# A change to a kernel

A Trainium2 kernel in raw Bass. Each change is traced through the code before it is run; then its result is given, and at the end why.

## The inputs

From the reference program:

~~~python
kernel_name = 'mk_hybrid_d1_jaxref_r4_de6e15'
~~~

The reference program's inputs, by name, type and shape:

~~~text
L0_attn_a_x: float32 [8, 512, 256]
L0_attn_a_ln1_g: float32 [256]
L0_attn_a_ln1_b: float32 [256]
L0_attn_a_ln2_g: float32 [256]
L0_attn_a_ln2_b: float32 [256]
L0_attn_a_rms_w: float32 [256]
L0_attn_a_in_proj_w: float32 [256, 512]
L0_attn_a_conv_w: float32 [256, 4]
L0_attn_a_conv_b: float32 [256]
L0_attn_a_x_proj_w: float32 [256, 96]
L0_attn_a_dt_proj_w: float32 [64, 256]
L0_attn_a_dt_proj_b: float32 [256]
L0_attn_a_A_log: float32 [256, 16]
L0_attn_a_D_param: float32 [256]
L0_attn_a_out_proj_w: float32 [256, 256]
L0_attn_a_ffn_w1: float32 [256, 1024]
L0_attn_a_ffn_b1: float32 [1024]
L0_attn_a_ffn_w2: float32 [1024, 256]
L0_attn_a_ffn_b2: float32 [256]
L0_attn_b_w_att_val: float32 [16, 16, 16]
L0_attn_b_wv_w: float32 [256, 256]
L0_attn_b_wv_b: float32 [256]
L0_attn_b_out_w: float32 [256, 256]
L0_attn_b_out_b: float32 [256]
L0_ffn_wf: float32 [256, 256]
L0_ffn_uf: float32 [256, 256]
L0_ffn_bf: float32 [256]
L0_ffn_wi: float32 [256, 256]
L0_ffn_ui: float32 [256, 256]
L0_ffn_bi: float32 [256]
L0_ffn_wc: float32 [256, 256]
L0_ffn_uc: float32 [256, 256]
L0_ffn_bc: float32 [256]
L0_ffn_wo: float32 [256, 256]
L0_ffn_uo: float32 [256, 256]
L0_ffn_bo: float32 [256]
L0_ffn_in_c: float32 [256]
~~~

## The kernel

This version passes the check below. Parts that the changes do not touch are left out, as marked.

~~~python
import numpy as np
import concourse.bass as bass
from concourse import mybir
from contextlib import ExitStack
F32 = mybir.dt.float32
BF16 = mybir.dt.bfloat16
ALU = mybir.AluOpType
ACT = mybir.ActivationFunctionType
AXIS = mybir.AxisListType
P = 128
D = 256
NB, L = 8, 512
NT = L // P
NF = D // P
NS = 16
SG = 4
# ... lines 17 to 22 left out
NH, HD = 16, 16
HU = NH // 2
# ... lines 25 to 32 left out
ATT_ROWS = ["wv_b", "out_b", "bo"]
NUNIT = 16
UNITS = [(f, q, jj) for f in range(NF) for q in range(2) for jj in range(4)]
POOL_HC = [u for u, (f, q, jj) in enumerate(UNITS) if jj == 0 and q == 1]
QK_ROWS = {"q": [(0,), (0,), (0, 1), (1, 2)], "k": [(0, 1, 2), (0, 1), (0,)]}
NROW = 6 * HD
# ... lines 39 to 120 left out
def build(nc, t_in, out):
    ctx = ExitStack()
    with ctx:
        sem = lambda name: ctx.enter_context(nc.semaphore(name))
# ... lines 125 to 133 left out
        part_dram = [dram(f"parts{i}", (2, NF, 3, HD, HU, L), BF16) for i in range(2)]
# ... lines 135 to 137 left out
        def place(stack, name, *shape, dt=F32):
# ... lines 139 to 141 left out
            if len(shape) > 1:
                names = " ".join(f"d{i}" for i in range(len(shape)))
                v = v.rearrange(f"p ({names}) -> p {names}", **{f"d{i}": s for i, s in enumerate(shape)})
# ... lines 145 to 147 left out
        feat = lambda v: v.rearrange("p (f t) -> p f t", f=NF)
# ... lines 149 to 173 left out
        relu = [feat(v)[:, i, :] for v in (K0, G0, G1, G2) for i in range(2)]
# ... lines 175 to 194 left out
        on, oT = sb2("on", NT, HU * HD), sb2("oT", NF, L)
# ... lines 196 to 198 left out
        H0, H1, H2, H3 = (sb2(f"second{i}", NT * D) for i in range(4))
        A0, A1 = (sb2(f"attend{i}", NT * D) for i in range(2))
# ... lines 201 to 203 left out
        att_rows, cuo = sb2("att_rows", len(ATT_ROWS), D), sb2("cuo", NT, D)
        x2 = [sb2(f"x2_{i}", NT, D) for i in range(3)]
        xs = [sb2(f"xs{i}", NT, D) for i in range(2)]
        xw = [sb2(f"xw{i}", NT, D) for i in range(2)]
        A2 = sb2("attend2", NT * D)
# ... lines 209 to 211 left out
        qp = [sb3(f"qp{i}", HU, L, dt=BF16) for i in range(3)]
        kp = [sb3(f"kp{i}", HU, L, dt=BF16) for i in range(3)]
        parts = [sb3(f"parts_sb{i}", 3, NF, L, dt=BF16) for i in range(2)]
# ... lines 215 to 237 left out
        set_gate, cuo_pe, cuo_ok = sem("set_gate"), sem("cuo_pe"), sem("cuo_ok")
        c2_init, x2_in, xwo_in = sem("c2_init"), [sem(f"x2_in{i}") for i in range(2)], [sem(f"xwo_in{i}") for i in range(2)]
        xc2_ok, th2_ok, x2_ok, a_var, a_rstd, xa_ok, x2b_ok = (sem(n) for n in ("xc2_ok", "th2_ok", "x2_ok", "a_var", "a_rstd", "xa_ok", "x2b_ok"))
        m2_pe, m2_act, m2_dve, cast_ok, sub_ok, v_ok = (sem(n) for n in ("m2_pe", "m2_act", "m2_dve", "cast_ok", "sub_ok", "v_ok"))
        part_sent, qk_in = [sem(f"part_sent{i}") for i in range(4)], [sem(f"qk_in{i}") for i in range(3)]
        set_v, set_k = sem("set_v"), sem("set_k")
# ... lines 244 to 273 left out
        def sp_first(e):
# ... lines 275 to 291 left out
            def bc_load(b, q):
# ... lines 293 to 295 left out
                src = bc_dram[b % 2].rearrange("(c s q g) t -> s q c (g t)", c=2, s=SG, q=2)
                for c in range(2):
                    e.dma_start(bcb[q][:, c].rearrange("p g t -> p (g t)"),
                                src[:, q, c].unsqueeze(0).to_broadcast([EB, SG, 2 * L])).then_inc(bc_in[q], 16)
# ... lines 300 to 366 left out
        def dve_first(e, own):
# ... lines 368 to 376 left out
            def moments(src, st, m):
                for t in range(NT):
                    ins = e.bn_stats(st[:, t, :], src[:, t, :])
# ... lines 380 to 385 left out
            def front_moments(b):
# ... lines 387 to 391 left out
                e.tensor_scalar(f_rs[:, 0, :].unsqueeze(2), f_mv[:, :, 1:2], EPS, None, ALU.add)
                e.tensor_scalar(f_rs[:, 1, :].unsqueeze(2), f_mv[:, :, 1:2], 1.0 + EPS, EPS * EPS, ALU.mult, ALU.add).then_inc(f_var, 1)
            def front_square(b):
                e.wait_ge(sq_ok, b + 1)
                e.tensor_scalar(f_sq, f_sq, 1.0 / D, EPS, ALU.mult, ALU.add).then_inc(f_var, 1)
            def norm_moments(src, which, var):
                moments(src, bg_stats[which], bg_mv[which])
                e.tensor_scalar(bg_neg[which].unsqueeze(2), bg_mv[which][:, :, 0:1], -1.0, None, ALU.mult)
                e.tensor_scalar(bg_rs[which].unsqueeze(2), bg_mv[which][:, :, 1:2], EPS, None, ALU.add).then_inc(var, 1)
            def conv(b, f):
                w = lambda k: conv_half[:, f * TAPS + k:f * TAPS + k + 1]
                cv = feat(mid0)[:, f, :]
# ... lines 404 to 406 left out
                own.up(e.tensor_scalar(cv, xi_pad[:, f, TAPS - 1:], w(TAPS - 1), conv_half[:, 8 + f:9 + f], ALU.mult, ALU.add))
                for k in range(TAPS - 1):
                    e.wait_ge(own.sem, own.n)
                    ins = e.scalar_tensor_tensor(cv, xi_pad[:, f, k:k + L], w(k), cv, ALU.mult, ALU.add)
# ... lines 411 to 413 left out
            def mid_xc(b):
# ... lines 415 to 419 left out
                e.scalar_tensor_tensor(xc[b % 2], dd_out[:, :, 0, :], 1.0, feat(mid0), ALU.add, ALU.mult).then_inc(xc_ok, 1)
            def mid_sz(b):
                e.wait_ge(tanh_ok, 2 * b + 2)
                e.scalar_tensor_tensor(sz[b % 2], dd_out[:, :, 1, :], 1.0, sz[b % 2], ALU.add, ALU.mult).then_inc(sz_ok, 1)
            def mid_soft(b):
                ln, w_ = dd_out[:, :, 0, :], dd_out[:, :, 1, :]
                e.wait_ge(soft_ok, b + 1)
                own.up(e.scalar_tensor_tensor(w_, w_, 1.0, feat(mid0), ALU.subtract, ALU.subtract))
                own.up(e.tensor_tensor(ln, ln, feat(mid1), ALU.add))
                e.wait_ge(own.sem, own.n)
                e.tensor_tensor(ln, ln, w_, ALU.subtract).then_inc(d_ok, 1)
            def scan(b, u):
# ... lines 432 to 436 left out
                for g in range(2):
                    e.wait_ge(dA_ok, 2 * n + g + 1)
                    e.tensor_tensor_scan(to[:, g, :], a[:, g, :], h[:, g, :], 0.0, ALU.mult, ALU.add).then_inc(scan_ok, 1)
# ... lines 440 to 442 left out
            def gated(b, f):
# ... lines 444 to 446 left out
                own.up(e.scalar_tensor_tensor(bank(4), x, col("D", f), bank(4), ALU.mult, ALU.add))
# ... lines 448 to 450 left out
            def back_sum(b):
                e.wait_ge(xh_back_in, 16 * (b + 1))
                for u in range(2):
                    tiles = slice(2 * u, 2 * u + 2)
                    ring_done(e, "out", b, u)
                    e.tensor_tensor(xh_back[:, tiles, :], halves(ring("out", b, u)), xh_back[:, tiles, :], ALU.add).then_inc(r_dve, 1)
# ... lines 457 to 461 left out
            def back_new(b):
                e.wait_ge(xs_ok, b + 1)
                for u in range(2):
                    tiles = slice(2 * u, 2 * u + 2)
                    ring_done(e, "ffn_out", b, u)
                    e.tensor_tensor(x_back[:, tiles, :], halves(ring("ffn_out", b, u)), x_back[:, tiles, :], ALU.add).then_inc(r_dve, 1)
# ... lines 468 to 471 left out
            def gate_in(b):
                ring_out(e, "gi", b, 1)
                for f in range(NF):
                    e.wait_ge(gth_ok, 4 * b + f + 1)
                    e.scalar_tensor_tensor(feat(X1)[:, f, :], feat(X1)[:, f, :], 1.0, ring("gc", b, f), ALU.add, ALU.mult).then_inc(r_dve, 1)
            def gate_state(b):
# ... lines 478 to 481 left out
                for f in range(NF):
                    e.wait_ge(gth_ok, 4 * b + 4)
                    e.scalar_tensor_tensor(c_state[:, f, :], ring("gf", b, f), 1.0, c_state[:, f, :], ALU.add, ALU.mult).then_inc(r_dve, 1)
                ring_out(e, "gf", b, 1)
                e.scalar_tensor_tensor(c_state, c_state, 0.5, feat(X1), ALU.mult, ALU.add).then_inc(c_new, 1)
# ... lines 487 to 521 left out
        def act_first(e, own):
# ... lines 523 to 549 left out
            def front_turned(b):
                for f in range(NF):
                    ring_done(e, "fturn", b, f)
                    e.activation(feat(T1)[:, f, :], ring("fturn", b, f), ACT.Copy, scale=col("rms_w", f)).then_inc(r_act, 1)
# ... lines 554 to 565 left out
            def mid_th(b):
# ... lines 567 to 569 left out
                e.activation(dd_out[:, :, 0, :], feat(mid0), ACT.Tanh).then_inc(tanh_ok, 1)
# ... lines 571 to 578 left out
            def mid_dt(b):
                for f in range(NF):
                    ring_done(e, "dt", b, f)
                    e.activation(feat(mid0)[:, f, :], ring("dt", b, f), ACT.Abs, bias=col("dt_b", f))
                    e.activation(feat(mid1)[:, f, :], ring("dt", b, f), ACT.Relu, bias=col("dt_b", f)).then_inc(r_act, 1)
            def mid_soft(b):
# ... lines 585 to 588 left out
                own.up(e.activation(dd_out[:, :, 1, :], feat(mid0), ACT.Identity, bias=1.0))
# ... lines 590 to 604 left out
            def apply(src, dst, which, done):
                for t in range(NT):
                    ins = e.activation(dst[:, t, :], src[:, t, :], ACT.Identity, scale=bg_rs[which][:, t:t + 1], bias=bg_nb[which][:, t:t + 1])
# ... lines 608 to 613 left out
            def back_turned(b):
                for f in range(NF):
                    ring_done(e, "bturn", b, f)
                    e.activation(feat(K1)[:, f, :], ring("bturn", b, f), ACT.Identity, scale=col("ln2_g", f),
# ... lines 618 to 627 left out
            def gate_turned(b):
                for f in range(NF):
                    ring_done(e, "gturn", b, f)
                    e.activation(feat(X0)[:, f, :], ring("gturn", b, f), ACT.Copy).then_inc(r_act, 1)
# ... lines 632 to 635 left out
            def gate_i(b):
                for f in range(NF):
                    ring_done(e, "gi", b, f)
                    e.activation(feat(X1)[:, f, :], ring("gi", b, f), ACT.Tanh, bias=half_bias[:, 2 + f:3 + f], scale=0.5).then_inc(r_act, 1)
# ... lines 640 to 700 left out
        def pool_first(e, own):
# ... lines 702 to 707 left out
            for f in range(NF):
                e.wait_ge(c_init, 1)
                e.tensor_scalar(c_state[:, f, :], c_state[:, f, :], in_c2[:, f:f + 1], None, ALU.add).then_inc(c_init, 1)
# ... lines 711 to 723 left out
            def front_scale(b):
# ... lines 725 to 727 left out
                e.tensor_tensor(tok(T0), tok(T0), over_tiles(row("ln1_b")), ALU.add).then_inc(h_ok, 1)
                e.wait_ge(h_ok, b + 1)
                e.wait_ge(xn_ok, b + 1)
                e.tensor_tensor(x_front, x_front, tok(T0), ALU.add).then_inc(xh_ok, 1)
# ... lines 732 to 749 left out
            def back_residual(b):
                e.wait_ge(x_back_in, 16 * (b + 1))
                own.up(e.tensor_tensor(x_back, x_back, over_tiles(row("ffn_b2")), ALU.add))
                e.wait_ge(own.sem, own.n)
                ring_out(e, "out", b, 1)
                e.tensor_tensor(x_back, x_back, xh_back, ALU.add).then_inc(xs_ok, 1)
# ... lines 756 to 786 left out
        def pe_first(e):
            e.wait_ge(w_small, 64)
            def turn(src, f, to):
                for t in range(NT):
                    ins = e.transpose(to[:, t * P:(t + 1) * P], src[:, t, f * P:(f + 1) * P], ident)
                return ins
            def product(to, terms):
                for k, (l, r) in enumerate(terms):
# ... lines 795 to 800 left out
            def turned(name, b, src):
                for f in range(NF):
                    ring_free(e, name, b, f)
                    turn(tok(src), f, ring(name, b, f)).then_inc(r_pe, 1)
# ... lines 805 to 807 left out
            def mid_in(b, name, part):
# ... lines 809 to 811 left out
                for f in range(NF):
                    ring_free(e, name, b, f)
                    w = slice(part * D + f * P, part * D + (f + 1) * P)
                    product(ring(name, b, f), [(w_in[:, k, w], feat(T1)[:, k, :]) for k in range(NF)]).then_inc(r_pe, 1)
# ... lines 816 to 843 left out
            def back_first(b, c):
# ... lines 845 to 850 left out
                product(ring(name, b, k), [(w1[:, j, c * P:(c + 1) * P], feat(K1)[:, j, :]) for j in range(NF)]).then_inc(r_pe, 1)
# ... lines 852 to 861 left out
            def gate_xwo(b):
# ... lines 863 to 865 left out
                for u in range(2):
                    ring_free(e, "xwo", b, u)
                    token_product(ring("xwo", b, u), u, feat(X0), wo).then_inc(r_pe, 1)
            def gate_one(b, name, g):
# ... lines 870 to 874 left out
                for f in range(NF):
                    ring_free(e, name, b, f)
                    w = slice(g * D + f * P, g * D + (f + 1) * P)
                    product(ring(name, b, f), [(wx[:, j, w], feat(X0)[:, j, :]) for j in range(NF)]
# ... lines 879 to 889 left out
                    gate_xwo(i - 2)
                    gate_one(i - 2, "gi", 1)
                if mid:
                    mid_in(i + 1, "z", 1)
                if back:
                    back_turn(i - 1)
                if mid:
                    mid_xp(i + 1)
                if s:
                    sums(i, 0)
                if back:
                    for c in range(4):
                        back_first(i - 1, c)
                if mid:
                    mid_dt(i + 1)
                if back:
                    for c in range(4, 8):
                        back_first(i - 1, c)
                if s:
                    sums(i, 1)
                if gate:
                    gate_one(i - 2, "gc", 2)
                if back:
                    back_second(i - 1, 0)
                if s:
                    sums(i, 2)
                if back:
                    back_second(i - 1, 1)
                if gate:
                    gate_one(i - 2, "gf", 0)
                if front_:
                    front(i + 2)
        PLACE, WHO = second_uses()
        misc = lambda name: bank(2 + PLACE[name] % 3)
        def misc_done(e, name):
            e.wait_ge(m2_pe, PLACE[name] + 1)
        def misc_out(e, name):
            k = PLACE[name]
            if WHO[k] == "act":
                e.wait_ge(m2_act, WHO[:k + 1].count("act"))
            else:
                e.wait_ge(m2_dve, WHO[:k + 1].count("dve"))
        def misc_free(e, name):
            k = PLACE[name] - 3
            if k >= 0:
                if WHO[k] == "act":
                    e.wait_ge(m2_act, WHO[:k + 1].count("act"))
                else:
                    e.wait_ge(m2_dve, WHO[:k + 1].count("dve"))
        def scores_at(p, s):
            u, n = (p + 1, 16 + s) if s < 16 else (p + 2, s - 16)
            return (u, n) if 0 <= u < NU else None
        def sp_second(e):
            e.wait_ge(yT_ok, 2 * NB)
            e.wait_ge(xh_sent[(NB - 1) % 4], 16 * ((NB - 1) // 4 + 1))
            e.dma_start(w_v, kn(t_in["w_v"])).then_inc(w_att, 16)
            e.dma_start(att_rows, t_in["att_rows"].partition_broadcast(P)).then_inc(w_att, 16)
            e.dma_start(w_o, kn(t_in["w_o"])).then_inc(w_att, 16)
            e.dma_start(w_q, t_in["w_q"].rearrange("p (f m) -> p f m", f=NF)).then_inc(w_att, 16)
            def x_load(b):
                i = b % 2
                if b >= 2:
                    e.wait_ge(x2_ok, b - 1)
                e.wait_ge(x1_sent[i], 16 * (b // 2 + 1))
                e.dma_start(xs[i], rows_of(x1_dram[b])).then_inc(x2_in[i], 16)
                e.wait_ge(xwo1_sent[i], 16 * (b // 2 + 1))
                e.dma_start(xw[i], rows_of(xwo1_dram[b])).then_inc(xwo_in[i], 16)
            def send(b, n, c):
                i = b % 2
                if b >= 2:
                    for u in (2 * b - 4, 2 * b - 3):
                        e.wait_ge(qk_in[u % 3], 112 * (u // 3 + 1))
                k = 2 if n == 0 else 0
                if c == 0:
                    e.wait_ge(cast_ok, 4 * b + k + 1)
                elif c == 1:
                    e.wait_ge(cast_ok, 4 * b + k + 2)
                else:
                    e.wait_ge(sub_ok, 4 * b + k + 2)
                for f in range(NF):
# ... lines 970 to 980 stand in the diff
                        e.dma_start(dst[block], part_dram[b % 2][n, f, cs[0]:cs[-1] + 1].rearrange("c e h t -> (c e) h t")
                                    ).then_inc(qk_in[s], 16)
                        r = block.stop
            x_load(0)
            x_load(1)
            for p in range(-3, NU + 2):
                b, odd = p // 2, p % 2
                if 0 <= p + 2 < NU:
                    fetch(p + 2)
                if odd and b + 2 < NB:
                    if b + 3 < NB and b + 3 >= 2:
                        x_load(b + 3)
                    for c in range(3):
                        send(b + 2, 1, c)
                if not odd and 0 <= b - 1 < NB:
                    misc_out(e, ("o", b - 1, 1))
                    e.dma_start(rows_of(x3_dram[b - 1]), x2[(b - 1) % 3]).then_inc(x3_sent[(b - 1) % 2], 16)
                if 0 <= p + 1 < NU:
                    u = p + 1
                    e.wait_ge(nm_ok, u + 1)
                    if u >= 2:
                        e.wait_ge(nm_in[(u - 2) % 3], 16 * ((u - 2) // 3 + 1))
                    e.dma_start(max_dram[u % 2].rearrange("c r t -> r c t"), nm_parts[0:NSC]).then_inc(nm_sent, 16)
                    e.wait_ge(nm_sent, 16 * (u + 1))
                    if u >= 3:
                        e.wait_ge(st_pe, NSC * (u - 2))
                    e.dma_start(qp[u % 3][NROW:NROW + 3, :, :],
                                max_dram[u % 2].rearrange("c (h r) t -> c h (r t)", h=HU)).then_inc(nm_in[u % 3], 16)
                if odd and b + 2 < NB:
                    for c in range(3):
                        send(b + 2, 0, c)
                if not odd and 0 <= b - 1 < NB:
                    misc_out(e, ("xwo", b - 1, 1))
                    e.dma_start(rows_of(xwo2_dram[b - 1]), tok(H2)).then_inc(xwo2_sent[(b - 1) % 2], 16)
            e.wait_ge(pv_pe, 8 * NU)
            e.wait_ge(x2_ok, NB)
            for b in range(NB):
                e.wait_ge(x3_sent[b % 2], 16 * (b // 2 + 1))
                e.dma_start(out_x[b], rows_of(x3_dram[b])).then_inc(out_in[b], 16)
                e.wait_ge(xwo2_sent[b % 2], 16 * (b // 2 + 1))
                e.dma_start(out_xwo[b], rows_of(xwo2_dram[b])).then_inc(out_in[b], 16)
            for b in range(NB):
                e.wait_ge(out_ok, b + 1)
                e.dma_start(out[b].rearrange("(t p) d -> p t d", p=P), out_x[b]).then_inc(out_sent[b % 2], 16)
            for i in range(2):
# ... lines 1026 to 1033 stand in the diff
                e.tensor_tensor(cuo[:, 2 * u:2 * u + 2, :], halves(bank(5 + u)), att_rows[:, 2, :].unsqueeze(1).to_broadcast([P, 2, D]),
                                ALU.add).then_inc(cuo_ok, 1)
            for i in range(2):
                e.wait_ge(x1_sent[i], 16 * NB // 2)
                e.wait_ge(xwo1_sent[i], 16 * NB // 2)
            def spread(src, which, var):
                for t in range(NT):
                    ins = e.bn_stats(stats[which][:, t, :], src[:, t, :])
                own.up(ins)
                e.wait_ge(own.sem, own.n)
                for t in range(NT):
                    ins = e.bn_aggr(mv[which][:, t, :], stats[which][:, t, :])
                own.up(ins)
                e.wait_ge(own.sem, own.n)
                e.tensor_scalar(rstd[which].unsqueeze(2), mv[which][:, :, 1:2], EPS, None, ALU.add).then_inc(var, 1)
            def apply(src, dst, which):
                for t in range(NT):
                    ins = e.tensor_scalar(dst[:, t, :], src[:, t, :], mv[which][:, t, 0:1], rstd[which][:, t:t + 1],
                                          ALU.subtract, ALU.mult)
                return ins
            used = Count(max_dve)
            def top(p, s):
                u, n = scores_at(p, s)
                e.wait_ge(max_pe, used.n + 1)
                if n == 0 and u >= 2:
                    e.wait_ge(nm_ok, u - 1)
                used.up(e.tensor_reduce(mx[u % 2][:, n:n + 1], bank(used.n % 2), AXIS.X, ALU.max))
            def minus(u):
                e.wait_ge(max_pe, used.n + 1)
                if u > 0:
                    e.wait_ge(nm_sent, 16 * u)
                used.up(e.tensor_scalar(nm[0:NSC, :], bank(used.n % 2)[0:NSC, 0:P], -1.0, None, ALU.mult))
                e.wait_ge(used.sem, used.n)
                own.up(e.tensor_copy(nm_parts[0:NSC, 0, :], nm[0:NSC, :]))
            def minus_part(u, c):
                e.wait_ge(own.sem, own.n)
                own.up(e.tensor_tensor(nm[0:NSC, :], nm[0:NSC, :], nm_parts[0:NSC, c - 1, :], ALU.subtract))
                e.wait_ge(own.sem, own.n)
                ins = e.tensor_copy(nm_parts[0:NSC, c, :], nm[0:NSC, :])
                if c == 2:
                    ins.then_inc(nm_ok, 1)
                else:
                    own.up(ins)
            def values_out(u, q):
                e.wait_ge(pv_pe, 8 * u + 4 * q + 4)
                if u >= 2 and q == 0:
                    misc_done(e, ("ends", u - 2, 1))
                e.tensor_copy(ot[u % 2][:, q, :], bank(7)).then_inc(ot_ok, 1)
            def divide(u):
                for k in range(2):
                    misc_done(e, ("ends", u, k))
                    p5 = misc(("ends", u, k)).rearrange("p (t h e) -> p t h e", t=2, e=VW)
                    own.up(e.reciprocal(rden[:, 2 * k:2 * k + 2, :].unsqueeze(3), p5[:, :, :, HD:HD + 1]))
                    e.wait_ge(own.sem, own.n)
                    if u > 0:
                        misc_done(e, ("on", u - 1))
                    for t in (2 * k, 2 * k + 1):
                        ins = e.tensor_tensor(on[:, t, :].rearrange("p (h e) -> p h e", e=HD), p5[:, t % 2, :, 0:HD],
                                              rden[:, t, :].unsqueeze(2).to_broadcast([P, HU, HD]), ALU.mult)
                    ins.then_inc(m2_dve, 1)
            def x3_add(b, k):
                if k == 0:
                    e.wait_ge(x2b_ok, b + 1)
                tiles = slice(2 * k, 2 * k + 2)
                misc_done(e, ("o", b, k))
                ins = e.tensor_tensor(x2[b % 3][:, tiles, :], halves(misc(("o", b, k))), x2[b % 3][:, tiles, :], ALU.add)
                ins.then_inc(m2_dve, 1)
            def x3_stats(b):
                misc_out(e, ("o", b, 1))
                spread(x2[b % 3], 1, g_var)
            def x3_apply(b):
                e.wait_ge(g_rstd, b + 1)
# ... lines 1106 to 1111 stand in the diff
            def front_apply(b):
                e.wait_ge(a_rstd, b + 1)
                if b > 0:
# ... lines 1115 to 1121 stand in the diff
                    misc_out(e, ("q", b, 1))
                else:
                    e.wait_ge(sub_ok, 4 * b + (1 if n else 3))
                if c == 0 and b > 0:
                    e.wait_ge(part_sent[2 * n + (b - 1) % 2], 96 * ((b - 1) // 2 + 1))
                e.tensor_copy(parts[n][:, c, :, :], src).then_inc(cast_ok, 1)
            def v_add(b, k):
                if b == 0 and k == 0:
                    e.wait_ge(set_v, 4)
                    e.wait_ge(w_att, 64)
                if b >= 2 and k == 0:
                    e.wait_ge(pv_pe, 8 * (2 * b - 2))
                misc_done(e, ("v", b, k))
                ps = halves(misc(("v", b, k)))
                for t in (2 * k, 2 * k + 1):
                    ins = e.tensor_tensor(v_sb[b % 2][:, t, :, 0:HD], ps[:, t % 2, :].rearrange("p (h e) -> p h e", e=HD),
                                          att_rows[:, 0, :].rearrange("p (h e) -> p h e", e=HD), ALU.add)
                ins.then_inc(m2_dve, 1)
            def gate_p(b):
                misc_out(e, ("gc", b, 1))
                e.scalar_tensor_tensor(H0, H0, 1.0, H3, ALU.add, ALU.mult).then_inc(p2_ok, 1)
            def gate_sum(b):
                misc_out(e, ("gf", b, 1))
                if b == 0:
                    e.wait_ge(c2_init, 1 + NF)
                else:
                    e.wait_ge(c2_new, b)
                own.up(e.scalar_tensor_tensor(feat(H3), feat(H3), 1.0, c_state, ALU.add, ALU.mult))
                e.wait_ge(own.sem, own.n)
                e.wait_ge(p2_ok, b + 1)
                e.scalar_tensor_tensor(c_state, feat(H3), 0.5, feat(H0), ALU.mult, ALU.add).then_inc(c2_new, 1)
            for p in range(-3, NU + 2):
                b, odd = p // 2, p % 2
                end, front, gate = 0 <= p - 1 < NU, odd and b + 2 < NB, 0 <= b - 1 < NB
                for s in range(NSC):
                    if scores_at(p, s):
                        top(p, s)
# ... lines 1159 to 1164 stand in the diff
                    if s == 6 and end:
                        divide(p - 1)
                    if s == 10 and front:
                        cast(b + 2, 1, 0)
                    if s == 12 and not odd and end:
                        x3_add(b - 1, 0)
                    if s == 13 and front:
                        cast(b + 2, 1, 1)
                    if s == 14 and not odd and end:
                        x3_add(b - 1, 1)
# ... lines 1175 to 1180 stand in the diff
                        minus(p + 1)
                    if 0 <= p + 1 < NU and s in (18, 19):
                        minus_part(p + 1, s - 17)
                    if s == 18 and not odd and 0 <= b + 1 < NB:
                        v_add(b + 1, 1)
                    if s == 18 and not odd and gate:
# ... lines 1187 to 1192 stand in the diff
                        gate_p(b - 1)
                    if s == 31 and odd and gate:
                        gate_sum(b - 1)
            for u in range(2):
                e.wait_ge(cuo_pe, 3 + u)
                e.tensor_tensor(cuo[:, 2 * u:2 * u + 2, :], halves(bank(2 + u)), att_rows[:, 2, :].unsqueeze(1).to_broadcast([P, 2, D]),
                                ALU.add).then_inc(cuo_ok, 1)
            def out_sum(b):
                e.wait_ge(out_in[b], 32)
                if b == 0:
                    e.wait_ge(cuo_ok, 4)
                e.tensor_tensor(out_xwo[b], out_xwo[b], cuo, ALU.add).then_inc(out_dve, 1)
            def out_add(b):
                e.wait_ge(out_tanh, b + 1)
                e.tensor_tensor(out_x[b], out_x[b], out_xwo[b], ALU.add).then_inc(out_ok, 1)
            out_sum(0)
            out_sum(1)
            for b in range(NB):
                if b + 2 < NB and (b + 2) % 3 != 2:
                    out_sum(b + 2)
                out_add(b)
        def act_second(e, own):
            for i in range(2):
                e.wait_ge(x1_sent[i], 16 * NB // 2)
                e.wait_ge(xwo1_sent[i], 16 * NB // 2)
            e.wait_ge(c_new, NB)
            def weigh(p, s):
                n = NSC * p + s
                e.wait_ge(st_pe, n + 1)
                if n >= NPW:
                    e.wait_ge(pv_pe, (n - NPW) // 4 + 1)
                e.activation(pw[n % NPW], bank(5 + n % 2), ACT.Exp, scale=HD ** -0.5).then_inc(exp_ok, 1)
            def front_tanh(b):
                e.wait_ge(xc2_ok, b + 1)
                e.activation(xw[b % 2], xw[b % 2], ACT.Tanh).then_inc(th2_ok, 1)
            def front_turned(b):
                if b > 0:
                    misc_done(e, ("v", b - 1, 1))
                    e.wait_ge(sub_ok, 4 * (b - 1) + 1)
                for f in range(NF):
                    misc_done(e, ("turn", b, f))
                    e.activation(feat(A1)[:, f, :], misc(("turn", b, f)), ACT.Copy).then_inc(m2_act, 1)
            def front_q(b):
                if b > 0:
                    e.wait_ge(sub_ok, 4 * (b - 1) + 3)
                for f in range(NF):
                    misc_done(e, ("q", b, f))
                    e.activation(feat(A2)[:, f, :], misc(("q", b, f)), ACT.Copy).then_inc(m2_act, 1)
            def on_out(u):
                misc_done(e, ("on", u))
                if u >= 2:
                    misc_done(e, ("o", u // 2 - 1, 1))
                e.activation(oT[:, u % 2, :], misc(("on", u)), ACT.Copy).then_inc(m2_act, 1)
            def gate_turned(b):
                for f in range(NF):
                    misc_done(e, ("gturn", b, f))
                    e.activation(feat(H1)[:, f, :], misc(("gturn", b, f)), ACT.Copy).then_inc(m2_act, 1)
            def gate_xwo(b):
                if b > 0:
                    e.wait_ge(xwo2_sent[(b - 1) % 2], 16 * ((b - 1) // 2 + 1))
                for k in range(2):
                    misc_done(e, ("xwo", b, k))
                    e.activation(tok(H2)[:, 2 * k:2 * k + 2, :], halves(misc(("xwo", b, k))), ACT.Copy).then_inc(m2_act, 1)
            def gate_act(b, f, name, dst, scale, bias):
                misc_done(e, (name, b, f))
                if name == "gf":
                    e.wait_ge(p2_ok, b + 1)
                if name == "gc" and b > 0:
                    e.wait_ge(c2_new, b)
                e.activation(feat(dst)[:, f, :], misc((name, b, f)), ACT.Tanh, bias=bias(f), scale=scale).then_inc(m2_act, 1)
            bias_i, bias_c, bias_f = lambda f: half_bias[:, 2 + f:3 + f], lambda f: col("bc", f), lambda f: half_bias[:, f:f + 1]
            for p in range(-3, NU + 2):
                b, odd = p // 2, p % 2
                end, front, gate = 0 <= p - 1 < NU, odd and b + 2 < NB, 0 <= b - 1 < NB
                for s in range(NSC):
                    if 0 <= p < NU:
                        weigh(p, s)
                    if s == 0 and front:
                        front_tanh(b + 2)
                    if s == 3 and odd and gate:
                        gate_act(b - 1, 1, "gi", H0, 0.5, bias_i)
                    if s == 8 and front:
                        front_turned(b + 2)
                    if s == 9 and end:
                        on_out(p - 1)
                    if s == 12 and front:
                        front_q(b + 2)
                    if s in (17, 21) and odd and gate:
                        gate_act(b - 1, (s - 17) // 4, "gc", H3, 1.0, bias_c)
                    if s == 22 and not odd and gate:
                        gate_turned(b - 1)
                    if s == 27 and not odd and gate:
                        gate_xwo(b - 1)
                    if s in (26, 30) and odd and gate:
                        gate_act(b - 1, (s - 26) // 4, "gf", H3, 0.5, bias_f)
                    if s == 31 and not odd and gate:
                        gate_act(b - 1, 0, "gi", H0, 0.5, bias_i)
            for b in range(NB):
                if b % 3 == 2:
                    e.wait_ge(out_pool, b // 3 + 1)
                else:
                    e.wait_ge(out_dve, b + 1 - (b + 1) // 3)
                e.activation(out_xwo[b], out_xwo[b], ACT.Tanh).then_inc(out_tanh, 1)
        def pool_second(e, own):
            e.wait_ge(yT_ok, 2 * NB)
            for i in range(2):
                e.memset(v_sb[i], 0.0).then_inc(set_v, 1)
# ... lines 1300 to 1305 stand in the diff
                e.memset(c_state, 0.0).then_inc(c2_init, 1)
                for f in range(NF):
                    e.wait_ge(c2_init, 1)
                    e.tensor_scalar(c_state[:, f, :], c_state[:, f, :], in_c2[:, f:f + 1], None, ALU.add).then_inc(c2_init, 1)
            def power(which, var, n, done):
# ... lines 1311 to 1316 stand in the diff
                e.wait_ge(x2_in[b % 2], 16 * (b // 2 + 1))
                if b >= 3:
                    e.wait_ge(xr2_ok, b - 2)
                    e.wait_ge(x3_sent[(b - 3) % 2], 16 * ((b - 3) // 2 + 1))
                e.tensor_tensor(x2[b % 3], xs[b % 2], xw[b % 2], ALU.add).then_inc(x2_ok, 1)
            def front_bias(b):
                e.wait_ge(xa_ok, b + 1)
                e.tensor_tensor(x2[b % 3], x2[b % 3], over_tiles(att_rows[:, 1, :]), ALU.add).then_inc(x2b_ok, 1)
            def sub(b, n, c):
                if c == 1:
                    e.wait_ge(cast_ok, 4 * b + (1 if n else 3))
                    if n:
                        misc_done(e, ("turn", b, 1))
                    else:
                        e.wait_ge(sub_ok, 4 * b + 2)
                    e.tensor_tensor(feat(A0), feat(A1 if n else A2), parts[n][:, 0, :, :], ALU.subtract).then_inc(sub_ok, 1)
                else:
                    e.wait_ge(cast_ok, 4 * b + (2 if n else 4))
                    e.tensor_tensor(parts[n][:, 2, :, :], feat(A0), parts[n][:, 1, :, :], ALU.subtract).then_inc(sub_ok, 1)
            for p in range(-3, NU + 2):
# ... lines 1337 to 1349 stand in the diff
                    power(1, g_var, b, g_rstd)
            for b in range(2, NB, 3):
                e.wait_ge(out_in[b], 32)
                e.wait_ge(cuo_ok, 4)
                e.tensor_tensor(out_xwo[b], out_xwo[b], cuo, ALU.add).then_inc(out_pool, 1)
        def pe_second(e):
            def turn(src, f, to):
                for t in range(NT):
                    ins = e.transpose(to[:, t * P:(t + 1) * P], src[:, t, f * P:(f + 1) * P], ident)
                return ins
            def product(to, terms):
                for k, (l, r) in enumerate(terms):
                    ins = e.matmul(to, l, r, start=k == 0, stop=k == len(terms) - 1)
                return ins
            def token_product(to, u, lhsT, rhs):
                for t in (2 * u, 2 * u + 1):
                    ins = product(halves(to)[:, t % 2, :], [(lhsT[:, k, t * P:(t + 1) * P], rhs[:, k, :]) for k in range(NF)])
                return ins
            def final_state(banks):
                for u in range(2):
                    token_product(bank(banks[u]), u, c_state, uo).then_inc(cuo_pe, 1)
            e.wait_ge(c_new, NB)
            final_state((5, 6))
            e.wait_ge(set_k, 3)
            e.wait_ge(w_att, 64)
            used = Count(max_pe)
            def score(p, s):
                u, n = scores_at(p, s)
                h, t = divmod(n, NT)
                if n == 0:
                    e.wait_ge(qk_in[u % 3], 112 * (u // 3 + 1))
                if used.n >= 2:
                    e.wait_ge(max_dve, used.n - 1)
                used.up(e.matmul(bank(used.n % 2), qp[u % 3][0:NROW, h, t * P:(t + 1) * P], kp[u % 3][0:NROW, h, :], start=True, stop=True))
            def max_turn(u):
                e.wait_ge(max_dve, used.n - 1 if u + 1 < NU else used.n)
                used.up(e.transpose(bank(used.n % 2)[0:NSC, 0:P], mx[u % 2], ident))
            def shifted(u, s):
                n = NSC * u + s
                q, kt, h = s // 16, s // 4 % 4, s // 16 * 4 + s % 4
                if s == 0:
                    e.wait_ge(nm_in[u % 3], 16 * (u // 3 + 1))
                if n >= 2:
                    e.wait_ge(exp_ok, n - 1)
                else:
                    e.wait_ge(cuo_ok, 2)
                e.matmul(bank(5 + n % 2), kp[u % 3][0:NROW + 3, h, kt * P:(kt + 1) * P], qp[u % 3][0:NROW + 3, h, :],
                         start=True, stop=True).then_inc(st_pe, 1)
            def values(u, g):
                b, f, q, kt = u // 2, u % 2, g // 4, g % 4
                e.wait_ge(exp_ok, NSC * u + 4 * g + 4)
                if g == 0:
                    misc_out(e, ("v", b, 1))
                if kt == 0 and 2 * u + q > 0:
                    e.wait_ge(ot_ok, 2 * u + q)
                for hh in range(4):
                    ins = e.matmul(bank(7)[hh * VW:(hh + 1) * VW, :], v_sb[b % 2][:, kt, f * HU + q * 4 + hh, :],
                                   pw[(NSC * u + 4 * g + hh) % NPW], start=kt == 0, stop=kt == NT - 1)
                ins.then_inc(pv_pe, 1)
            def end_turn(u, k):
                e.wait_ge(ot_ok, 2 * u + 2)
                misc_free(e, ("ends", u, k))
                for t in (2 * k, 2 * k + 1):
                    for q in range(2):
                        at = (t % 2 * 2 + q) * P
                        ins = e.transpose(misc(("ends", u, k))[:, at:at + P], ot[u % 2][:, q, t * P:(t + 1) * P], ident)
                ins.then_inc(m2_pe, 1)
            def end_on(u):
                misc_out(e, ("ends", u, 1))
                misc_free(e, ("on", u))
                for t in range(NT):
                    ins = e.transpose(misc(("on", u))[:, t * P:(t + 1) * P], on[:, t, :], ident)
                ins.then_inc(m2_pe, 1)
            def token_tile(name, b, t, lhsT, rhs):
                k = t // 2
                if t % 2 == 0:
                    misc_free(e, (name, b, k))
                ins = product(halves(misc((name, b, k)))[:, t % 2, :], [(lhsT[:, j, t * P:(t + 1) * P], rhs[:, j, :]) for j in range(NF)])
                if t % 2 == 1:
                    ins.then_inc(m2_pe, 1)
# ... lines 1430 to 1433 left out
            def front_turn(b, f):
                e.wait_ge(xa_ok, b + 1)
                misc_free(e, ("turn", b, f))
                turn(tok(A0), f, misc(("turn", b, f))).then_inc(m2_pe, 1)
            def front_q(b, f):
                misc_out(e, ("turn", b, 1))
                misc_free(e, ("q", b, f))
                product(misc(("q", b, f)), [(w_q[:, f, :], feat(A1)[:, f, :])]).then_inc(m2_pe, 1)
            def gate_turn(b, f):
                e.wait_ge(xr2_ok, b + 1)
                misc_free(e, ("gturn", b, f))
                turn(tok(H0), f, misc(("gturn", b, f))).then_inc(m2_pe, 1)
            def gate_xwo(b, t):
                if t == 0:
                    misc_out(e, ("gturn", b, 1))
                token_tile("xwo", b, t, feat(H1), wo)
            def gate_term(b, name, g, f, k):
# ... lines 1451 to 1457 left out
                l, r = (wx[:, k, w], feat(H1)[:, k, :]) if k < 2 else (uh[:, k - 2, w], c_state[:, k - 2, :])
# ... lines 1459 to 1461 left out
            for p in range(-3, NU + 2):
                b, odd = p // 2, p % 2
                end, front, gate = 0 <= p - 1 < NU, odd and b + 2 < NB, 0 <= b - 1 < NB
                for s in range(NSC):
# ... lines 1466 to 1489 left out
                    if 15 <= s < 19 and not odd and 0 <= b + 1 < NB:
                        token_tile("v", b + 1, s - 15, feat(A1), w_v)
# ... lines 1492 to 1566 left out
~~~

## The check

Each version is built for the chip and then run in the instruction-level simulator with its race detector on. The run must end, and the outputs must be finite and agree with the reference within bounds. A version can fail by a data race, a semaphore race, a deadlock, NaN or inf, wrong values, a read of memory that it has not written, or a refusal by the build. The simulator fills memory that was never written with NaN and refuses most reads of bytes that still belong to an earlier tile. The race detector takes semaphore waits and drains, with what follows from them, as order. Queue order serves between TensorE's matmuls and transposes, except in the row-tile case below; on another engine it does not order a compute instruction's write after an earlier compute instruction's read, whatever the distance. It also counts as data races, when nothing orders them, two engines on one PSUM bank and 32-partition quadrant, reads included; two matmuls from different row tiles of one tiling mode into one bank and quadrant; and two Pool instructions in which different Q7 cores both read or both write the same 16 partitions, the cores being counted from each operand's start partition. A wait on an engine's compute instruction covers its earlier compute instructions. Most reads of SBUF or PSUM bytes last written under another tensor's name are refused, padding included.

## Change 1, to the kernel above

~~~diff
--- before.py
+++ after.py
@@ -970,11 +970,10 @@
                     e.dma_start(part_dram[i][n, f, c].rearrange("e h t -> h e t"), parts[n][:, c, f]).then_inc(part_sent[2 * n + i], 16)
             def fetch(u):
                 b, f, s = u // 2, u % 2, u % 3
-                for n in range(2):
-                    e.wait_ge(part_sent[2 * n + b % 2], 96 * (b // 2 + 1))
                 if u >= 3:
                     e.wait_ge(st_pe, NSC * (u - 2))
-                for n, (name, dst) in enumerate([("q", qp[s]), ("k", kp[s])]):
+                for n, name, dst in ((1, "k", kp[s]), (0, "q", qp[s])):
+                    e.wait_ge(part_sent[2 * n + b % 2], 96 * (b // 2 + 1))
                     r = 0
                     for cs in QK_ROWS[name]:
                         block = slice(r, r + len(cs) * HD)
@@ -1026,8 +1025,6 @@
                 e.wait_ge(out_sent[i], 16 * NB // 2)
         def dve_second(e, own):
             e.wait_ge(yT_ok, 2 * NB)
-            for i in range(3):
-                e.memset(kp[i][NROW:NROW + 3], 1.0).then_inc(set_k, 1)
             e.wait_ge(w_att, 64)
             for u in range(2):
                 e.wait_ge(cuo_pe, u + 1)
@@ -1106,6 +1103,21 @@
                 if b > 0:
                     e.wait_ge(c2_new, b)
                 apply(x2[b % 3], tok(H0), 1).then_inc(xr2_ok, 1)
+            def first_x2():
+                e.wait_ge(cuo_ok, 2)
+                e.wait_ge(xwo_in[0], 16)
+                e.tensor_tensor(xw[0], xw[0], cuo, ALU.add).then_inc(xc2_ok, 1)
+                e.wait_ge(th2_ok, 1)
+                e.wait_ge(x2_in[0], 16)
+                e.tensor_tensor(x2[0], xs[0], xw[0], ALU.add).then_inc(x2_ok, 1)
+            def first_sub(c):
+                if c == 1:
+                    e.wait_ge(cast_ok, 3)
+                    e.wait_ge(sub_ok, 2)
+                    e.tensor_tensor(feat(H0), feat(A2), parts[0][:, 0, :, :], ALU.subtract).then_inc(sub_ok, 1)
+                else:
+                    e.wait_ge(cast_ok, 4)
+                    e.tensor_tensor(parts[0][:, 2, :, :], feat(H0), parts[0][:, 1, :, :], ALU.subtract).then_inc(sub_ok, 1)
             def front_stats(b):
                 e.wait_ge(x2_ok, b + 1)
                 spread(x2[b % 3], 0, a_var)
@@ -1115,7 +1127,10 @@
                     e.wait_ge(sub_ok, 4 * b)
                 apply(x2[b % 3], tok(A0), 0).then_inc(xa_ok, 1)
             def cast(b, n, c):
-                src = feat(A0) if c else feat(A1 if n else A2)
+                if c:
+                    src = feat(H0) if b == 0 and n == 0 else feat(A0)
+                else:
+                    src = feat(A1 if n else A2)
                 if c == 0 and n == 1:
                     misc_out(e, ("turn", b, 1))
                 elif c == 0:
@@ -1159,6 +1174,8 @@
                     if s == 3 and end:
                         values_out(p - 1, 1)
                     if s == 1 and front:
+                        if b + 2 == 0:
+                            first_x2()
                         front_stats(b + 2)
                     if s == 5 and front:
                         front_apply(b + 2)
@@ -1175,6 +1192,8 @@
                         x3_stats(b - 1)
                     if s == 14 and front:
                         cast(b + 2, 0, 0)
+                        if b + 2 == 0:
+                            first_sub(1)
                     if s == 16 and not odd and 0 <= b + 1 < NB:
                         v_add(b + 1, 0)
                     if 0 <= p + 1 < NU and s == 17:
@@ -1187,6 +1206,8 @@
                         x3_apply(b - 1)
                     if s == 18 and front:
                         cast(b + 2, 0, 1)
+                        if b + 2 == 0:
+                            first_sub(2)
                     if s == 20 and 0 <= p < NU:
                         values_out(p, 0)
                     if s == 23 and odd and gate:
@@ -1300,6 +1321,8 @@
             for i in range(2):
                 e.wait_ge(set_v, i + 1)
                 e.memset(v_sb[i][:, :, :, HD:HD + 1], 1.0).then_inc(set_v, 1)
+            for i in range(3):
+                e.memset(kp[i][NROW:NROW + 3], 1.0).then_inc(set_k, 1)
             e.wait_ge(w_att, 64)
             e.wait_ge(cuo_ok, 2)
             def restart():
@@ -1311,6 +1334,8 @@
                 e.wait_ge(var, n)
                 e.tensor_tensor(rstd[which], rstd[which], neg_half[:, 0:NT], ALU.pow).then_inc(done, 1)
             def front_x2(b):
+                if b == 1:
+                    e.wait_ge(sub_ok, 4)
                 e.wait_ge(xwo_in[b % 2], 16 * (b // 2 + 1))
                 e.tensor_tensor(xw[b % 2], xw[b % 2], cuo, ALU.add).then_inc(xc2_ok, 1)
                 e.wait_ge(th2_ok, b + 1)
@@ -1337,13 +1362,18 @@
                 b, odd = p // 2, p % 2
                 front, gate = odd and b + 2 < NB, not odd and 0 <= b - 1 < NB
                 if front:
-                    front_x2(b + 2)
+                    if b + 2 > 0:
+                        front_x2(b + 2)
                     power(0, a_var, b + 3, a_rstd)
-                    front_bias(b + 2)
+                    if b + 2 > 0:
+                        front_bias(b + 2)
                     sub(b + 2, 1, 1)
                     sub(b + 2, 1, 2)
-                    sub(b + 2, 0, 1)
-                    sub(b + 2, 0, 2)
+                    if b + 2 > 0:
+                        sub(b + 2, 0, 1)
+                        sub(b + 2, 0, 2)
+                    else:
+                        front_bias(0)
                 if p == -3:
                     restart()
                 if gate:
~~~

### Trace

1. The hunks, in order.
- `fetch`: the two `part_sent` waits move into the loop; k is loaded before q. Touches `part_dram`, `kp`, `qp`, `qk_in`.
- `dve_second`: the three `kp[i][NROW:NROW + 3]` memsets with `set_k` are removed.
- New `first_x2` and `first_sub` on VectorE: `xw[0]`, `xs[0]`, `x2[0]`, `cuo`, `H0`, `A2`, `parts[0]`; `xc2_ok`, `th2_ok`, `x2_ok`, `cast_ok`, `sub_ok`.
- `cast`: for b = 0, n = 0, c = 1 the source becomes `H0`.
- VectorE loop, p = -3: `first_x2` at s = 1, `first_sub(1)` at s = 14, `first_sub(2)` at s = 18.
- `pool_second`: the `kp` memsets arrive here.
- `front_x2`: `wait_ge(sub_ok, 4)` for b = 1.
- Pool loop: for batch 0, `front_x2` and `sub(0, 0, ·)` go, and `front_bias(0)` moves after `sub(0, 1, 2)`.

2. `fetch`. Each `send` issues NF = 2 DMAs, three sends per n: 6 × 16 = 96, matching the wait. `QK_ROWS` has 4 + 3 = 7 blocks, 7 × 16 = 112, unchanged. fetch(0) at p = -2: waits `st_pe` not needed, `part_sent[2]` ≥ 96 before the three k loads of `part_dram[0][1]`, `part_sent[0]` ≥ 96 before the four q loads of `part_dram[0][0]`. fetch(3): b = 1, semaphores 3 and 1, 96. Last, u = 15: b = 7, semaphores 3 and 1, 96 × 4 = 384, after `st_pe` ≥ NSC × 13. Each half is read only after its own six sends. The overwrite side is closed by `send`'s `qk_in` waits at 112 multiples, which cover both halves.

3. The `kp` memsets on Pool. NROW = 96, so partitions 96 to 98, bf16, SBUF: legal for GpSimd. The k blocks fill 48 + 32 + 16 = 96 rows, 0 to 95, so fetch does not overlap them. TensorE holds `e.wait_ge(set_k, 3)`; all three increments still come from one engine. Both engines begin with `wait_ge(yT_ok, 2 * NB)`, and no wait left with the removed block. Does the Q7 rule bite? The check counts cores from each operand's start partition. The `kp` memset writes partitions 96 to 111's group with the first core; a 128-partition write from partition 0 writes that group with core 6. The neighbours are `e.memset(v_sb[i][:, :, :, HD:HD + 1], 1.0)` for i = 1, whose increment (`set_v` 4) Pool never waits on, directly before the `kp` memsets; the loop waits only for `set_v` 1 and 2. The Trainium skill, "GPSIMD Engine Reference", states that consecutive Pool instructions are no barrier between cores, the harm there being reads of what another core wrote. The check's wording is wider: different cores both writing the same 16 partitions, with no condition on bytes. The ones-memset of `v_sb[1]` and the memset of `kp[0][96:99]` meet that wording, with no wait between them.

4. The later neighbour. After the memsets Pool waits `w_att` 64 and `cuo_ok` 2; `cuo_ok` follows `cuo_pe`, which TensorE raises before its `set_k` wait, so neither covers the memsets. The next Pool write, `power(0, a_var, 1, a_rstd)`, writes `rstd[0]` from partition 0 after `a_var` ≥ 1. At p = -3, `scores_at(-3, s)` gives u = -2 or -1, so VectorE has waited on no `max_pe` by then, and nothing links `set_k` to `a_var`. This second pair is also unordered, core 0 against core 6 on partitions 96 to 111.

5. `first_x2`. `cuo` is VectorE's own write; `wait_ge(cuo_ok, 2)` orders the read. `xwo_in[0]` 16, then `xc2_ok` 1; ScalarE `front_tanh(0)` waits on it and raises `th2_ok` 1; then `x2_in[0]` 16 and `x2_ok` 1; `front_stats(0)` waits `x2_ok` 1. The semaphores `xc2_ok` and `x2_ok` now have two producers. Pool's `front_x2(1)` sits behind `power(0, a_var, 1)` and the new `sub_ok` 4, both after VectorE's increments, so value 1 has one source. `x_load(2)` waits `x2_ok` ≥ 1 before rewriting `xs[0]` and `xw[0]`, which covers both reads.

6. `sub_ok` in batch 0. Pool `sub(0, 1, 1)` gives 1 (after `cast_ok` 1), `sub(0, 1, 2)` gives 2 (after `cast_ok` 2). VectorE `first_sub(1)` waits `cast_ok` 3 and `sub_ok` 2, gives 3. `cast(0, 0, 1)` waits `sub_ok` 3, reads `H0`, gives `cast_ok` 4. `first_sub(2)` waits 4 and gives `sub_ok` 4. The fifth increment, Pool's `sub(1, 1, 1)`, follows `front_x2(1)`'s wait at 4. Every value has one source. Consumers: `send(0, 0, 2)` waits 0 + 2 + 2 = 4; `front_q(1)` waits 3 before rewriting `A2`; `front_apply(1)` waits 4 before rewriting `A0`. A cycle? Pool's increments 1 and 2 need only casts at s = 10 and 13, ahead of s = 14; none forms.

7. `H0` as scratch. It is written by `first_sub(1)` under its own name before either read. The next write is `x3_apply(0)` at p = 2, which has no `c2_new` wait for b = 0. Is that write ordered after the reads? `front_apply(1)` at p = -1 has VectorE wait `sub_ok` ≥ 4, covering `first_sub(2)` and the earlier cast; that line closes it. Whether `H0`'s bytes had first-phase users: the placement lines are left out. VectorE has passed `yT_ok` 16, the `x1_sent` and `xwo1_sent` totals, and `c_new` ≥ NB through `cuo_pe`. Dtypes (fp32 minus bf16 into fp32 or bf16, all SBUF, partition 0) are legal for VectorE.

8. `front_bias(0)` moved. It formerly supplied `xa_ok` ≥ 1 before `sub(0, 1, 1)` overwrote `A0`. That sub still waits `cast_ok` 1 and `misc_done(("turn", 0, 1))`, after TensorE's `xa_ok` wait and its reads of `A0`. `front_bias(0)` keeps its own `xa_ok` wait, covering `spread` and `apply` on `x2[0]`; `x3_add(0, 0)` waits `x2b_ok` 1. `restart()` writes `c_state` after `cuo_ok` 2, unchanged.

9. Weighing. The fetch order, the semaphore counts, `H0` within the second phase and `front_bias` all close on printed lines. What stays open, beside the first-phase users of `H0`'s bytes, is steps 3 and 4: Pool memsets starting at partition 96, unordered against full-height Pool writes before and after, so different cores write one 16-partition group. The tensors differ, which leaves some doubt, but the check's rule names partitions, not bytes, and the missing order holds on every schedule. The forecast is a data race reported at the `kp` memsets on Pool, early in the second phase.

Verdict before the run: it fails with a data race (chance of passing: 42 in 100).

### Result

The version failed with a data race.

~~~text
RaceCondition: Serialization hazard (Pool instruction with Q7 core 6 writing SBUF partitions 96-111 then Pool instruction with Q7 core 0 writing SBUF partitions 96-111): the earlier instruction is Pool instruction #262 and engine Pool is only synchronized with Pool instructions through #260 when the current instruction issues; two Q7 cores both reading, or both writing, the same 16 SBUF partitions at the same time can corrupt data and hang the Pool engine (seen on trn2 hardware). Make the Pool engine wait for the earlier instruction's completion before it issues the current one.
Earlier instruction:
I-9102 :  PL Memset wait:S[set_v]>=2 out=[dt.float32@v_sb1_set+16:[[2048, 128], [32, 64]]] mode=Const constant=1065353216  update:S[set_v]++1
Current instruction:
I-9103 :  PL Memset out=[dt.bfloat16@kp0_set+393216:[[4096, 3], [1, 4096]]] mode=Const constant=16256  update:S[set_k]++1
~~~

## Trying a fix

Step 3 found this pair: #262 is the ones-memset of `v_sb[1]` (core 6), followed by the `kp[0]` memset (core 0), while Pool is synchronized only through #260. A wait for `set_v` 4 closes it; a wait for `set_k` 3 closes step 4's pair.

~~~diff
--- before.py
+++ after.py
@@ -1322,6 +1322,8 @@
                 e.wait_ge(set_v, i + 1)
                 e.memset(v_sb[i][:, :, :, HD:HD + 1], 1.0).then_inc(set_v, 1)
+            e.wait_ge(set_v, 4)
             for i in range(3):
                 e.memset(kp[i][NROW:NROW + 3], 1.0).then_inc(set_k, 1)
+            e.wait_ge(set_k, 3)
             e.wait_ge(w_att, 64)
             e.wait_ge(cuo_ok, 2)
~~~

`set_v` gets exactly four increments, all from earlier Pool memsets, and `set_k` exactly three, so neither wait can deadlock. The three `kp` memsets share one start partition and hence one core. Every later full-height Pool instruction then follows them. What remains is a fault hidden behind this one, most likely in left-out placement: first-phase users of the bytes of `kp` or `H0` that the new writers may not have waited for. Chance of passing: 77 in 100.

The patched version passed the check.

The run confirms that the two waits close the reported pair and let no other fault show, in the check only, not on a chip. The patch cures the fault: it supplies completion order and leaves the change whole. It gives up the overlap of Pool's neighbouring memsets. `e.wait_ge(set_k, 3)` could also stand later, before `power(0, a_var, b + 3, a_rstd)`. No run tested either wait alone, so the need for the second rests on step 4's reading of the code, not on a message.

## Why change 1 failed

The deciding rule is that two Pool instructions in which different Q7 cores both read, or both write, one group of 16 partitions need a completion wait or an explicit drain between them, whatever the bytes. Here both write. It comes from the check, which counts cores from each operand's start partition. Before the change the `kp` memsets ran on VectorE, outside that rule.

The message reports the hazard as seen on trn2 hardware. The Trainium skill, "GPSIMD Engine Reference", confirms that consecutive Pool instructions are no barrier between cores.

The trace in hindsight. The forecast before the first run was right, and step 3 decided it. The result settles step 9's doubt, "The tensors differ": the check reports the pair although `v_sb1_set` and `kp0_set` are different tensors. Step 4's second pair was not reported, since the run stopped earlier; the patched version orders it as well. Step 7 left open the first-phase users of `H0`'s bytes, because the placement lines are left out. The try's forecast named the same risk for `kp` and `H0`; the patched version keeps both uses and passes, so neither troubles the check.

To carry over. When an instruction is moved onto Pool, count the Q7 cores of each operand from that operand's start partition. Where another Pool instruction before or after it reads a 16-partition group that it reads, or writes one that it writes, with another core, check that a completion wait or an explicit drain orders the two, even if the tensors differ.
